# A change to a kernel

A Trainium2 kernel in raw Bass. Each change is traced through the code before it is run; then its result is given, and at the end why.

## The inputs

The reference program's inputs, by name, type and shape:

~~~text
x: float32 [384, 1024]
src: int32 [12288]
dst: int32 [12288]
edge_type_5: int32 [12288]
L0_gnn_edge_type_weights: float32 [4]
L0_gnn_wq: float32 [1024, 1024]
L0_gnn_bq: float32 [1024]
L0_gnn_wk: float32 [1024, 1024]
L0_gnn_bk: float32 [1024]
L0_gnn_wv: float32 [1024, 1024]
L0_gnn_bv: float32 [1024]
L0_gnn_wiq: float32 [1024, 1024]
L0_gnn_biq: float32 [1024]
L0_gnn_wik: float32 [1024, 1024]
L0_gnn_bik: float32 [1024]
L0_gnn_wiv: float32 [1024, 1024]
L0_gnn_biv: float32 [1024]
L0_gnn_wo: float32 [1024, 1024]
L0_gnn_bo: float32 [1024]
L0_mix_wq: float32 [1024, 1024]
L0_mix_wk: float32 [1024, 1024]
L0_mix_wv: float32 [1024, 1024]
L0_mix_wo: float32 [1024, 1024]
L0_mix_bo: float32 [1024]
L0_ffn_expert_sel: float32 [32, 1024]
L0_ffn_keys: float32 [32, 1024, 512]
L0_ffn_values: float32 [32, 512, 1024]
~~~

## The kernel

This version passes the check below. Parts that the changes do not touch are left out, as marked.

~~~python
from contextlib import ExitStack
import concourse.bass as bass
from concourse import mybir
F32 = mybir.dt.float32
FR = mybir.dt.float32r
F16 = mybir.dt.float16
I32 = mybir.dt.int32
U32 = mybir.dt.uint32
ACT = mybir.ActivationFunctionType
ALU = mybir.AluOpType
AX_X = mybir.AxisListType.X
P = 128
N = 384
NT = N // P
D = 1024
DC = D // P
H = 16
HD = D // H
E = 12288
EC = E // P
LAYERS = EC // 2
GROUPS = [0, 3, 1, 4, 2, 5]
GROUP = 16
FAR_EDGE = 1048576.0
NE = 32
ES = 512
EF = ES // P
TOPK = 4
HALF = 512
LANES = 64
SHARE = 32
WHOLE = NE // 2
FIXED = 8
LATE = NE - 4
SHARES_MAX = 44
TURNS_MAX = 1 + (SHARES_MAX + 3) // 4
SEATS = LATE + 4 * TURNS_MAX + 4
SLOTS = WHOLE + TURNS_MAX + 2
FAR = 4096.0
NOBODY = 2048.0
NEG = -1.0e30
EPS_LN = 1e-5
EPS_MIX = 1e-6
RAW = 4
SUB = 4
RING = 8
PTS = 4
PAIRS = H // 2
EARLY = 4
SPLIT_STEP = 8
STEPS = PAIRS * NT
XRING = 18
BLOCK = 4
LEAD = 3
BIAS_PIECES = 4
TABLE_AT = 6
MAGIC = 0x5F3759DF - 0x40000000 - 0x400000
PROJ = [("mq", "F"), ("mk", "T"), ("mv", "T"), ("v", "F"), ("mo", "T"), ("q", "F"), ("v2", "T"),
        ("k", "F"), ("q2", "F"), ("k2", "F"), ("o", "T")]
CHUNKS = 4 * len(PROJ)
SUBS = 2 * CHUNKS
COLS = ["bq", "bk", "bv", "biq", "bik"]
CONSTS_AT = [("ident", P), ("after", P), ("ones", P), ("pair", P), ("iota", N), ("layer", EC), ("own", 2 * NT), ("first", NE)]
N_CONST = 4
N_ROWS = 3
def plan_jobs():
# ... lines 67 to 70 left out
    jobs, bank, signalled, sub, at = {}, 0, 0, 0, 0
# ... lines 72 to 91 left out
def gps_layer_kernel(nc, x, edges, etw, W, cols, rows, selT, keys, values, C, xt_dram, out):
# ... lines 93 to 95 left out
    with ctx:
        def sb(name, shape, dt):
            return ctx.enter_context(nc.sbuf_tensor(name, shape, dt))
        def sem(name):
            return ctx.enter_context(nc.semaphore(name))
        arena0 = (nc.sbuf_base + 31) // 32 * 32
        arena = sb("arena", [P, 3 * 6144 + 3 * 3072 + 32 + NT * N + D + 16 * D], F32)
        def at(name, shape, dt, off):
            return nc.alloc_sbuf_tensor_at(name, shape, dt, offset=arena0 + off)
        KB = 1024
        A0, A1, A2, F0, F1, F2 = 0, 24 * KB, 48 * KB, 72 * KB, 84 * KB, 96 * KB
        MASK = 108 * KB + 128
        BIV = MASK + NT * N * 4
        RAW_AT = BIV + 4 * KB
        WH_AT, WL_AT = RAW_AT + 32 * KB, RAW_AT + 48 * KB
# ... lines 111 to 142 left out
        at_place, before = list(range(XRING)), {}
# ... lines 144 to 163 left out
        i8f = at("i8f", [P, NT, 8], F32, route + 3776)
        small = at("small", [P, 13, NE], F32, route + 4 * KB)
        pos_h = at("pos_h", [P, 2, NT * TOPK], F16, route + 6656)
        inslot_h = at("inslot_h", [P, NT, TOPK, SLOTS], F16, route + 7 * KB)
        slot1h_h = at("slot1h_h", [P, NT, TOPK, SLOTS], F16, route + 9 * KB)
        picked = at("picked", [P, NT, TOPK, NE], F32, route + 11 * KB)
        lane1h_h = at("lane1h_h", [P, NT * TOPK, P], F16, route + 13 * KB)
        cmp = at("cmp", [P, SEATS - NE, NE], F16, route)
        cmp_seat = at("cmp_seat", [P, NE, NE], F16, route + 10 * KB)
        lane1h = at("lane1h", [P, NT * TOPK, P], F32, F0 + 8 * KB)
        late_table = F2 + 8 * KB
        tabf = at("tabf", [P, SLOTS], F32, late_table)
        tokf = at("tokf", [P, SLOTS], F32, late_table + 128)
        lane_less = at("lane_less", [P, LANES], F32, late_table + 3 * KB)
        rank01 = at("rank01", [P, NT, 2], F32, late_table + 3 * KB + 256)
        stack = at("stack", [P, NE], F32, late_table + 3 * KB + 384)
        parts = [at(f"parts{t}", [P, P], F32, late_table + 2 * KB + 512 * (t % 2)) for t in range(NT)]
        gate01 = at("gate01", [P, 1], F32, late_table + 3 * KB + 320)
        pair0 = at("pair0", [P, NT, P], F32, A2 + 20 * KB)
        m8 = at("m8", [P, NT, 8], F32, late_table + 256)
        pos = at("pos", [P, 4, NT * TOPK], F32, late_table + 384)
        gidx = at("gidx", [P, SLOTS], I32, late_table + 576)
        slot1h = at("slot1h", [P, NT, TOPK, SLOTS], F32, late_table + 704)
        expert_of = at("expert_of", [P, SEATS], F32, late_table + 2240)
        slotx = at("slotx", [P, SEATS], I32, late_table + 2560)
        acc = sb("acc", [P, NT, D], F32)
        mask = at("mask", [P, NT, N], F32, MASK)
        etmp = sb("etmp", [P, 2, HALF], F32)
        xg = etmp[:, :, :].rearrange("p a b -> p (a b)")
        biv_b = at("biv_b", [P, D], F32, BIV)
        call = sb("c_all", [P, sum(w for _, w in CONSTS_AT)], F32)
        cst, width = {}, 0
# ... lines 196 to 199 left out
        plane = [nc.dram_tensor(f"plane{k}", (N * N, 1), F32).ap() for k in range(2)]
        key_dram = nc.dram_tensor("key_dram", (E, 1), F32).ap()
        plane_rows = [p.rearrange("(t p m) o -> p t (m o)", p=P, m=N) for p in plane]
        ident, after, ones = cst["ident"], cst["after"], cst["ones"]
# ... lines 204 to 222 left out
        banks = ctx.enter_context(nc.psum_tensor("ps", [P, 8, 512], F32))
        ps = [banks[:, b, :] for b in range(8)]
# ... lines 225 to 274 left out
        s_xt = sem("s_xt")
        s_xtt = sem("s_xtt")
        s_xtd = sem("s_xtd")
        s_r = sem("s_r")
        s_rv = sem("s_rv")
        s_xtc = sem("s_xtc")
        s_half = sem("s_half")
        s_zero = sem("s_zero")
        s_movable = sem("s_movable")
        s_lane = sem("s_lane")
        s_gate = sem("s_gate")
        s_mem = sem("s_mem")
        s_1h = sem("s_1h")
        s_token = sem("s_token")
        s_pair0 = sem("s_pair0")
        s_rank01 = sem("s_rank01")
        s_stack = sem("s_stack")
        s_part = sem("s_part")
        s_parted = sem("s_parted")
# ... lines 294 to 299 left out
        s_tab = sem("s_tab")
# ... lines 301 to 316 left out
        def nth_split(s):
            return s + 1
        def unit_masked(u):
            return jobs["k21"]["first"] + u + 1 if u < EARLY else att_free + u + 1
        def normed_by_act(u):
            return u % (2 * NT) == 2 * NT - 1
        elu_banks = []
        def head_rows(side):
            return slice(HD * side, HD * side + HD)
        def exps(act, u):
            act.wait_ge(s_free, unit_masked(u))
            if u >= RING:
                act.wait_ge(s_t, u - RING + 1)
            nc.scalar.activation(pr[:, u % RING, :], sm[:, u % RING, :], ACT.Exp, scale=-1.0, bias=mx[:, 1, u:u + 1],
                                 accum_out=mx[:, 2, u:u + 1]).then_inc(s_e, 1)
        def attention_act(act, split_out):
            def normed(u):
                act.wait_ge(s_rv_a, u // 2 + 1)
                nc.scalar.activation(pr[:, u % RING, :], pr[:, u % RING, :], ACT.Copy, scale=mx[:, 3, u:u + 1]).then_inc(s_pa, 1)
            def turned_even(i):
                hp, n = i // NT, i % NT
                act.wait_ge(s_t, 2 * i + 1)
                if hp >= 2:
                    act.wait_ge(s_pv, hp - 1)
                nc.scalar.activation(pT[:, 2 * (hp % 2), :, n * P:(n + 1) * P],
                                     ps[4 + 2 * i % 3][:, 0:N].rearrange("p (c n) -> p c n", n=P), ACT.Copy).then_inc(s_pt, 1)
            def pair_hi(hp):
                act.wait_ge(s_pv, hp + 1)
                nc.scalar.activation(mbh[:, hp, :], ps[7][:, 0:N], ACT.Copy).then_inc(s_oh_hi, 1)
            for i in range(STEPS + 6):
                if 0 <= i - 3 < STEPS:
# ... lines 348 to 357 left out
        def edge_values(link):
            typ = ef[:, 2, :]
            link(nc.vector.tensor_scalar(code[:, :], typ, 0.0, w4[:, 4, 0:1], ALU.is_equal, ALU.mult))
            for k in range(1, 4):
                link(nc.vector.tensor_scalar(junk[:, 0:EC], typ, float(k), w4[:, 4, k:k + 1], ALU.is_equal, ALU.mult))
                link(nc.vector.tensor_tensor(code[:, :], code[:, :], junk[:, 0:EC], ALU.add))
        def masked(dve, u):
            dve.wait_ge(s_s, u + 1)
            if u >= RING:
                dve.wait_ge(s_e, u - RING + 1)
            nc.vector.tensor_tensor_reduce(out=sm[:, u % RING, :], in0=ps[u % 4][:, 0:N], in1=mask[:, u // 2 % NT, :], scale=-float(HD) ** -0.5,
                                           scalar=3.0e38, op0=ALU.add, op1=ALU.min, accum_out=mx[:, 1, u:u + 1])\
                .then_inc(s_free, 1)
        def inverse(dve, i):
            dve.wait_ge(s_e, 2 * i + 2)
            nc.vector.reciprocal(mx[:, 3, 2 * i:2 * i + 2], mx[:, 2, 2 * i:2 * i + 2]).then_inc(s_rv_a, 1)
        def attention_dve(dve, split_out):
            def turned_odd(i):
                hp, n = i // NT, i % NT
                dve.wait_ge(s_t, 2 * i + 2)
                if hp >= 2:
                    dve.wait_ge(s_pv, hp - 1)
                nc.vector.tensor_copy(pT[:, 2 * (hp % 2) + 1, :, n * P:(n + 1) * P],
                                      ps[4 + (2 * i + 1) % 3][:, 0:N].rearrange("p (c n) -> p c n", n=P)).then_inc(s_pto, 1)
            def pair_lo(hp):
                dve.wait_ge(s_oh_hi, hp + 1)
                nc.vector.tensor_tensor(mbl[:, hp, :], ps[7][:, 0:N], mbh[:, hp, :].bitcast(F32), ALU.subtract).then_inc(s_o, 1)
            for i in range(STEPS + 6):
                if EARLY // 2 <= i < STEPS:
# ... lines 387 to 397 left out
        def attention_pool(pool):
            for i in range(STEPS):
                pool.wait_ge(s_rv_a, i + 1)
                for u in (2 * i, 2 * i + 1):
                    if normed_by_act(u):
                        continue
                    nc.gpsimd.tensor_scalar(pr[:, u % RING, :], pr[:, u % RING, :], mx[:, 3, u:u + 1], None, ALU.mult).then_inc(s_p, 1)
# ... lines 405 to 418 left out
            def turn(u):
                if normed_by_act(u):
                    pe.wait_ge(s_pa, u // (2 * NT) + 1)
                else:
                    pe.wait_ge(s_p, u + 1 - u // (2 * NT))
                if u >= 3:
                    pe.wait_ge((s_pto, s_pt)[u % 2], (u - 1) // 2)
                for c in range(NT):
                    last = nc.tensor.transpose(ps[4 + u % 3][:, c * P:(c + 1) * P], pr[:, u % RING, c * P:(c + 1) * P], ident[:, :])
                last.then_inc(s_t, 1)
            def values_of(hp):
                pe.wait_ge(s_pt, NT * hp + NT)
                pe.wait_ge(s_pto, NT * hp + NT)
                if hp >= 1:
                    pe.wait_ge(s_o, hp)
                for c in range(NT):
                    for side in range(2):
                        h = 2 * hp + side
                        last = nc.tensor.matmul(ps[7][head_rows(side), 0:N], v2[:, c, h * HD:(h + 1) * HD], pT[:, h % PTS, c, :],
                                                start=(c == 0), stop=(c == NT - 1))
                last.then_inc(s_pv, 1)
# ... lines 440 to 459 left out
        def bank_filled(eng, j, b):
            if b == j["banks"] - 1 and j["sub_end"] > j["sub"]:
                eng.wait_ge(s_used, j["sub_end"])
            else:
                eng.wait_ge(s_bank, j["signals"] + b + 1)
        def split_early(name):
            k = order.index(name)
            return k + 1 == len(order) or jobs[order[k + 1]]["kind"] is not None
        def load_done(c):
            return 16 * (c // RAW + 1)
        def ring_landed(c, j):
            return 16 * (loads_before[c] + 1) + 16 * j
        def spent(c):
            return before[c] // 2 + 1
        def keys_at(s):
            return 8 * s - 4 if s >= 2 else 8 * s
        def values_at(s):
            return 8 * s + 8 if s == 1 or 2 <= s < WHOLE - 1 else 4 if s == 0 else 8 * WHOLE - 4
# ... lines 478 to 495 left out
            def expert_chunks(src_ap, first_seat, c):
                e = [sp.value_load(slotx[0:1, q:q + 1], min_val=0, max_val=NE - 1) for q in (first_seat, first_seat + 1)]
                for half in range(2):
                    for side in range(2):
                        n = c + 2 * half + side
                        sp.wait_ge(s_spent, spent(n))
                        sp.dma_start(ring[at_place[n]], src_ap[bass.ds(e[side], 1), half].rearrange("a p k n -> p (a k) n"))\
                            .then_inc(s_ring[at_place[n]], 16)
            def rows_out(sp):
                for t in range(NT):
                    sp.wait_ge(s_xt, (1, 2, 4)[t])
                    sp.dma_start(xt_dram[t * P:(t + 1) * P, :], xt[:, t, :]).then_inc(s_xtd, 16)
# ... lines 508 to 562 left out
        def _(pool):
# ... lines 564 to 569 left out
            def rows_of_keys(k):
                g = GROUP * GROUPS[k]
                pool.dma_start(key_rows[k % 3][:, :], key_dram[g * P:(g + GROUP) * P, :].rearrange("e o -> o e").to_broadcast([P, GROUP * P]))\
                    .then_inc(s_rowk[k % 3], 16)
# ... lines 574 to 622 left out
            def pool_wait(s, value):
                pool.wait_ge(s, value)
                pool.sem_inc(s_seen, 1)
            def gather(s, p, count):
                nc.gpsimd.tensor_copy(gcol[p][:, :], gidx[:, bass.ds(s, 1)]).then_inc(s_pch, 1)
                pool_wait(s_pch, count)
                nc.gpsimd.indirect_dma_start(xg, None, xt_dram, bass.IndirectOffsetOnAxis(gcol[p][:, :].bitcast(U32), 0),
                                             bounds_check=N - 1, oob_is_err=False).then_inc(s_g[p], 16)
# ... lines 631 to 634 left out
            pool.wait_ge(s_pch, 1)
            pool.wait_ge(s_xtd, 16 * NT)
            pool.wait_ge(s_tab, 1)
            nc.gpsimd.indirect_dma_start(xg, None, xt_dram, bass.IndirectOffsetOnAxis(gidx[:, 1:2].bitcast(U32), 0),
                                         bounds_check=N - 1, oob_is_err=False).then_inc(s_g[1], 16)
# ... lines 640 to 653 left out
        def _(act):
            act.dma_start(call[:, 0:P], C["all"][:, 0:P]).then_inc(s_ident, 16)
            act.wait_ge(s_edges, 16)
            nc.scalar.activation(ef[:, 0:3, :], ei[:, :, :], ACT.Copy).then_inc(s_ef, 1)
            act.wait_ge(s_x[NT - 1], 16)
            act.dma_start(w4[:, 0, :], etw.to_broadcast([P, 4])).then_inc(s_const, 16)
            act.dma_start(call[:, P:], C["all"][:, P:]).then_inc(s_const, 16)
            act.dma_start(col[:, :, :], cols).then_inc(s_const, 16)
# ... lines 662 to 664 left out
            def link(ins):
                chain[0] += 1
                ins.then_inc(s_ach, 1)
                act.wait_ge(s_ach, chain[0])
            def split(upto):
                for s in range(done[0], min(upto, SUBS)):
                    c = s // 2
                    act.wait_ge(s_load[c % RAW], load_done(c))
                    if s >= SUB:
                        act.wait_ge(s_used, s - SUB + 1)
                    nc.scalar.activation(wh[:, s % SUB], raw[:, c % RAW, 2 * (s % 2):2 * (s % 2) + 2, :], ACT.Copy)\
                        .then_inc(s_hi, 1)
                done[0] = max(done[0], min(upto, SUBS))
            def bank_of(j, b):
                return ps[4 * j["set"] + b]
# ... lines 680 to 683 left out
            act.wait_ge(s_keyt, 1)
            nc.scalar.activation(key_t[0:EC, :], ps[0][0:EC, 0:P], ACT.Copy).then_inc(s_keyc, 1)
            split(1)
            act.wait_ge(s_shift, 1)
            nc.scalar.activation(xn[:, NT - 1, 0:HALF], acc[:, NT - 1, 0:HALF], ACT.Identity, scale=mv2[:, NT - 1, 2:3],
                                 bias=mv2[:, NT - 1, 3:4]).then_inc(s_xn_a, 1)
            for name in order:
# ... lines 691 to 703 left out
                if name == "o1":
                    for to, what in ((after_h, after), (ones_h, ones), (iota_h, cst["iota"][:, 0:P])):
                        nc.scalar.activation(to, what, ACT.Copy).then_inc(s_half, 1)
                    nc.scalar.activation(rank_of_lane.rearrange("p (h a b) -> p h a b", h=P // SHARE, b=BLOCK),
                                         cst["iota"][:, 0:P].rearrange("p (h b a) -> p h a b", h=P // SHARE, b=BLOCK), ACT.Copy).then_inc(s_half, 1)
                oh_ = int(name[-1]) if name[-1].isdigit() else 0
                for b in range(j["banks"]):
# ... lines 711 to 716 left out
                    if base in ("xT", "mT"):
                        bank_filled(act, j, b)
                        if name == "mT0" and b == 0:
                            act.wait_ge(s_bias, BIAS_PIECES * (NT + 1))
                            act.wait_ge(s_init, 16 * 3 * NT)
                        nc.scalar.activation((xnh if base == "xT" else mbh)[:, 4 * oh_ + b, :], pb[:, 0:N], ACT.Copy).then_inc(s_ahi, 1)
                    elif base in into:
                        bank_filled(act, j, b)
# ... lines 725 to 738 left out
            def turned_rows(t, half):
                act.wait_ge(s_xtt, 2 * t + half + 1)
                nc.scalar.activation(xtT[:, 4 * half:4 * half + 4, t * P:(t + 1) * P],
                                     ps[turn_banks[t][half]][:, :].rearrange("p (c t) -> p c t", t=P), ACT.Copy).then_inc(s_xtc, 1)
            def parts_out(t):
                act.wait_ge(s_part, t + 1)
                nc.scalar.activation(parts[t][:, :], ps[part_banks[t]][:, 0:P], ACT.Copy).then_inc(s_parted, 1)
            def gate_exp(t):
                act.wait_ge(s_r, t + 1)
                nc.scalar.activation(gates[:, t, :], ps[logit_banks[t]][:, NE * (t % 2):NE * (t % 2) + NE], ACT.Exp, scale=-1.0).then_inc(s_ra, 1)
# ... lines 749 to 758 left out
            parts_out(2)
            gate_exp(2)
            for half in range(2):
                act.wait_ge(s_first, half + 1)
                nc.scalar.activation(xgT[0][:, 4 * half:4 * half + 4, :], x_halves[half], ACT.Copy).then_inc(s_xa, 1)
            act.wait_ge(s_token, 1)
            act.wait_ge(s_in, 1)
            for t in range(NT):
                nc.scalar.activation(slot1h_h[:, t, :, :], inslot_h[:, t, :, :], ACT.Copy, scale=token[:, t:t + 1]).then_inc(s_1s, 1)
            act.wait_ge(s_xtd, 16 * NT)
            for t in range(NT):
                act.wait_ge(s_1h, t + 1)
                ks = slice(t * TOPK, (t + 1) * TOPK)
                nc.scalar.activation(lane1h[:, ks, :], lane1h_h[:, ks, :], ACT.Copy).then_inc(s_lane, 1)
            def x_evict(s, p):
                act.wait_ge(s_xT, s)
                nc.scalar.activation(xgT[p][:, 0:4, :], x_halves[0], ACT.Copy).then_inc(s_xa, 1)
            def h_evict(s, gate=None, shared=False):
                if shared:
                    act.wait_ge(s_spent, 4 * s + 2)
                else:
                    act.wait_ge(s_spent, (2, 6)[s] if isinstance(s, int) and s < 2 else 4 * s)
                nc.scalar.activation(hsb[:, :], ps[0][:, :], ACT.Relu, scale=tabf[:, bass.ds(s, 1)] if gate is None else gate).then_inc(s_h, 1)
            def hT_evict(s, p):
                act.wait_ge(s_hT, s + 1)
                nc.scalar.activation(hT[p][:, :, :], ps[1][:, :].rearrange("p (c t) -> p c t", t=P), ACT.Copy).then_inc(s_he, 1)
            def y_hi(s, v, first=False, after_last=0):
                act.wait_ge(s_spent, 3 + v if first else 4 * s + 5 + v - after_last)
                if not first:
                    act.wait_ge(s_put, 6 * s - 3 + 3 * v)
                nc.scalar.activation(yh[:, v, :], ps[4 + v], ACT.Copy).then_inc(s_yh, 1)
            def act_slot(s, p, first=False, x_ahead=True):
                h_evict(s + 1)
                if x_ahead:
                    x_evict(s + 2, p)
                hT_evict(s + 1, 1 - p)
                for v in range(2):
                    y_hi(s, v, first)
            act.wait_ge(s_first, 3)
            for side in range(2):
                half = slice(LANES * side, LANES * side + LANES)
                nc.scalar.activation(gate01[half, :], ps[1][half, 8 + side:9 + side], ACT.Copy).then_inc(s_gate0, 1)
            act.wait_ge(s_gate0, 2)
            h_evict(0, gate01[:, :])
            hT_evict(0, 0)
            act.wait_ge(s_slots, 1)
            y_hi(0, 0, first=True)
            x_evict(1, 1)
            y_hi(0, 1, first=True)
            act.wait_ge(s_gate, 2)
            h_evict(1)
            x_evict(2, 0)
            hT_evict(1, 1)
            act_slot(1, 1)
            with act.Fori(1, WHOLE // 2 - 1) as j:
                for p in range(2):
                    act_slot(2 * j + p, p)
            act_slot(WHOLE - 2, 0)
# ... lines 817 to 827 left out
        def _(dve):
            chain = [0]
            def link(ins):
                chain[0] += 1
                ins.then_inc(s_dch, 1)
                dve.wait_ge(s_dch, chain[0])
            done = [0]
            units = [0]
            def same_keys(u):
                k, c = u // 4, u % 4
                if c == 0:
                    dve.wait_ge(s_rowk[k % 3], 16 * (k // 3 + 1))
                for q in range(4 * c, 4 * c + 4):
                    g = GROUP * GROUPS[k] + q
                    link(nc.vector.scalar_tensor_tensor(junk[:, :], key_rows[k % 3][:, q * P:(q + 1) * P], ef[:, 3, g:g + 1],
                                                        after[:, :], ALU.is_equal, ALU.mult, accum_out=dup[:, g:g + 1]))
                if c == 3:
                    gs = slice(GROUP * GROUPS[k], GROUP * GROUPS[k] + GROUP)
                    nc.vector.scalar_tensor_tensor(idx[:, gs], dup[:, gs], FAR_EDGE, ef[:, 3, gs], ALU.mult, ALU.add).then_inc(s_idx, 1)
            def split(upto):
                for s in range(done[0], min(upto, SUBS)):
                    dve.wait_ge(s_hi, nth_split(s))
                    nc.vector.tensor_tensor(wl[:, s % SUB], raw[:, (s // 2) % RAW, 2 * (s % 2):2 * (s % 2) + 2, :],
                                            wh[:, s % SUB].bitcast(F32), ALU.subtract).then_inc(s_lo, 1)
                    if s >= jobs["mq1"]["sub_end"]:
                        for u in range(units[0], min(units[0] + (2 if s == jobs["mk0"]["sub_end"] else 1), 4 * len(GROUPS))):
                            same_keys(u)
                            units[0] += 1
                done[0] = max(done[0], min(upto, SUBS))
            def row_stats(t, k):
                link(nc.vector.bn_stats(stats[:, t, k, :], acc[:, t, k * 512:(k + 1) * 512]))
            def norms(t0, t1, out_tile, done_sem, parts):
# ... lines 860 to 872 left out
                for t in range(t0, t1):
                    for k in range(parts):
                        cs = slice(k * width, (k + 1) * width)
                        nc.vector.tensor_scalar(out_tile[:, t, cs], acc[:, t, cs], mv2[:, t, 0:1], mv2[:, t, 2:3],
                                                ALU.subtract, ALU.mult).then_inc(done_sem, 1)
            for t in range(NT):
                dve.wait_ge(s_x[t], 16)
# ... lines 880 to 888 left out
            link(nc.vector.scalar_tensor_tensor(root, rest, 1.5, root, ALU.add, ALU.mult))
            nc.vector.scalar_tensor_tensor(rest, mean, -1.0, root, ALU.mult, ALU.mult).then_inc(s_shift, 1)
            for t in range(NT - 1):
                nc.vector.tensor_scalar(xn[:, t, :], acc[:, t, :], mv2[:, t, 0:1], mv2[:, t, 2:3], ALU.subtract, ALU.mult).then_inc(s_xn, 1)
            nc.vector.tensor_scalar(xn[:, NT - 1, HALF:], acc[:, NT - 1, HALF:], mv2[:, NT - 1, 0:1], mv2[:, NT - 1, 2:3],
                                    ALU.subtract, ALU.mult).then_inc(s_xn, 1)
            def first_lo(kb, done_sem):
                dve.wait_ge(s_hi, nth_split(0))
                nc.vector.tensor_tensor(wl[:, 0, kb], raw[:, 0, kb, :], wh[:, 0, kb].bitcast(F32), ALU.subtract).then_inc(done_sem, 1)
            first_lo(0, s_lo_first)
            done[0] = 1
# ... lines 900 to 904 left out
            for name in order:
# ... lines 906 to 936 left out
                for b in range(j["banks"]):
# ... lines 938 to 946 left out
                    if base in ("xT", "mT"):
# ... lines 948 to 950 left out
                        nc.vector.tensor_tensor(lo[:, 4 * half + b, :], pb[:, 0:N], hi[:, 4 * half + b, :].bitcast(F32),
                                                ALU.subtract).then_inc(s_free, 1)
                    elif base in parts:
                        hi, lo = parts[base]
# ... lines 955 to 957 left out
                        nc.vector.scalar_tensor_tensor(lo[:, o, :], pb[:, 0:N], col[:, colno[bias_of[base]], o:o + 1],
                                                       hi[:, o, :].bitcast(F32), ALU.add, ALU.subtract).then_inc(s_free, 1)
                    elif base in ("mq", "mk"):
                        width = N if base == "mq" else HALF
# ... lines 962 to 1008 left out
                if name == "o0":
# ... lines 1010 to 1012 left out
                    link(nc.vector.tensor_scalar(lane_less.rearrange("p (g a b) -> p g a b", g=LANES // SHARE, b=BLOCK),
                                                 cst["iota"][:, 0:LANES].rearrange("p (g b a) -> p g a b", g=LANES // SHARE, b=BLOCK),
                                                 -float(LANES), None, ALU.add))
                    nc.vector.tensor_reduce(stack[:, :], ident.rearrange("p (q e) -> p e q", e=NE), AX_X, ALU.add).then_inc(s_stack, 1)
                    nc.vector.tensor_scalar(token, cst["own"][:, NT:2 * NT], NOBODY - FAR, None, ALU.add).then_inc(s_token, 1)
                if name == "o1":
                    dve.wait_ge(s_free, j["first"] + j["banks"] + att_units)
            rv = [0]
            def step(ins):
                rv[0] += 1
                ins.then_inc(s_rv, 1)
            def steps_done():
                dve.wait_ge(s_rv, rv[0])
            def rlink(ins):
                step(ins)
                steps_done()
            iota = cst["iota"]
            def four(a, inner):
                return a.to_broadcast([P, NT, TOPK, inner])
            def sigmoid(t0, t1):
                dve.wait_ge(s_ra, t1 + 1)
                rlink(nc.vector.tensor_scalar(gates[:, t0:t1, :], gates[:, t0:t1, :], 1.0, None, ALU.add))
                rlink(nc.vector.reciprocal(gates[:, t0:t1, :], gates[:, t0:t1, :]))
                for t in range(t0, t1):
                    step(nc.vector.max(m8[:, t, :], gates[:, t, :]))
                steps_done()
            def choose(t0, t1):
                for t in range(t0, t1):
                    step(nc.vector.max_index(i8[:, t, :], m8[:, t, :], gates[:, t, :]))
                steps_done()
                rlink(nc.vector.tensor_copy(i8f[:, t0:t1, :], i8[:, t0:t1, :]))
                rlink(nc.vector.tensor_tensor(oh[:, t0:t1, :, :], iota[:, None, None, 0:NE].to_broadcast([P, t1 - t0, TOPK, NE]),
                                              i8f[:, t0:t1, 0:TOPK, None].to_broadcast([P, t1 - t0, TOPK, NE]), ALU.is_equal))
                nc.vector.tensor_reduce(member[:, t0:t1, :], oh[:, t0:t1, :, :].rearrange("p t k e -> p t e k"), AX_X, ALU.max).then_inc(s_mem, t1 - t0)
            def lanes_of_pair0(t0, t1, made):
                dve.wait_ge(s_rank01, made)
                rlink(nc.vector.scalar_tensor_tensor(rank01[:, t0:t1, :], member[:, t0:t1, 0:2], -float(LANES),
                                                     ps[1][:, 2 * t0:2 * t1].rearrange("p (t h) -> p t h", h=2), ALU.mult, ALU.add))
                nc.vector.tensor_tensor(pair0[:, t0:t1, :].rearrange("p t (h r) -> p t h r", r=LANES),
                                        lane_less[:, None, None, :].to_broadcast([P, t1 - t0, 2, LANES]),
                                        rank01[:, t0:t1, :, None].to_broadcast([P, t1 - t0, 2, LANES]), ALU.is_equal).then_inc(s_pair0, 1)
            sigmoid(0, 2)
            choose(0, 2)
# ... lines 1056 to 1066 left out
            def tiles(row):
                return row[:, None, :].to_broadcast([P, NT, NE])
# ... lines 1069 to 1112 left out
            slot_h = pos_h[:, 1, :].rearrange("p (t k) -> p t k", k=TOPK)
            nc.vector.tensor_tensor(inslot_h[:, :, :, :], four(iota_h[:, None, None, 0:SLOTS], SLOTS), four(slot_h[:, :, :, None], SLOTS),
                                    ALU.is_equal).then_inc(s_in, 1)
            for t in range(NT):
                ks = slice(t * TOPK, (t + 1) * TOPK)
                nc.vector.tensor_tensor(lane1h_h[:, ks, :], rank_of_lane[:, None, :].to_broadcast([P, TOPK, P]),
                                        pos_h[:, 0, ks, None].to_broadcast([P, TOPK, P]), ALU.is_equal).then_inc(s_1h, 1)
            dve.wait_ge(s_r, NT + 3)
            nc.vector.tensor_scalar(gidx[:, :], ps[5][:, 0:SLOTS], -1.0, NOBODY, ALU.mult, ALU.add).then_inc(s_tab, 1)
            step(nc.vector.tensor_scalar(tokf[:, :], ps[5][:, 0:SLOTS], -1.0, NOBODY, ALU.mult, ALU.add))
            nc.vector.tensor_tensor(slot1h[:, :, :, :], inslot_h[:, :, :, :], four(m8[:, :, 0:TOPK, None], SLOTS), ALU.mult).then_inc(s_gate, 1)
            rlink(nc.vector.tensor_scalar(slots[:, :], mores[:, NE - 1:NE], 7.0, None, ALU.add))
            dve.wait_ge(s_first, 3)
            seats = iota[:, 0:NE, None].to_broadcast([P, NE, NE])
            step(nc.vector.tensor_tensor(cmp_seat[:, :, :], seat[:, None, :].to_broadcast([P, NE, NE]), seats, ALU.is_equal))
            step(nc.vector.tensor_tensor(cmp[:, :, :], mores[:, None, :].to_broadcast([P, SEATS - NE, NE]),
                                         iota[:, 0:SEATS - NE, None].to_broadcast([P, SEATS - NE, NE]), ALU.is_le))
            steps_done()
            step(nc.vector.tensor_tensor(cmp_seat[:, :, :], cmp_seat[:, :, :], iota[:, None, 0:NE].to_broadcast([P, NE, NE]), ALU.mult))
            step(nc.vector.tensor_reduce(expert_of[:, NE:SEATS], cmp[:, :, :], AX_X, ALU.add))
            steps_done()
            rlink(nc.vector.tensor_reduce(expert_of[:, 0:NE], cmp_seat[:, :, :], AX_X, ALU.add))
            rlink(nc.vector.tensor_scalar(slotx[:, :], expert_of[:, :], float(NE - 1), None, ALU.min))
            nc.vector.tensor_single_scalar(slots[:, :], slots[:, :], 2, ALU.logical_shift_right).then_inc(s_slots, 1)
            dve.wait_ge(s_slots, 1)
            def x_evict(s, p):
                dve.wait_ge(s_xT, s)
                nc.vector.tensor_copy(xgT[p][:, 4:8, :], x_halves[1]).then_inc(s_xd, 1)
            def place_of(s, p):
                nc.vector.tensor_scalar(place[p][:, :], iota[:, :], tokf[:, bass.ds(s, 1)], None, ALU.is_equal).then_inc(s_place, 1)
            def y_lo(s, v):
                dve.wait_ge(s_yh, 2 * s + v + 1)
                nc.vector.tensor_tensor(yl[:, v, :], ps[4 + v], yh[:, v, :].bitcast(F32), ALU.subtract).then_inc(s_yl, 1)
            def y_add(s, g, bank):
                dve.wait_ge(s_put, 6 * s + g + 1)
                rows_of = acc[:, g % NT, g // NT * HALF:(g // NT + 1) * HALF]
                nc.vector.tensor_tensor(rows_of, ps[bank], rows_of, ALU.add).then_inc(s_add, 1)
            def dve_slot(s, p, x_ahead=True):
                for g in range(6):
                    y_add(s - 1, g, put_banks[g])
                if x_ahead:
                    x_evict(s + 2, p)
                place_of(s, p)
                for v in range(2):
                    y_lo(s, v)
            dve.wait_ge(s_r, NT + 4)
            nc.vector.tensor_copy(tabf[:, :], ps[6][:, 0:SLOTS]).then_inc(s_gate, 1)
            place_of(0, 0)
            y_lo(0, 0)
            x_evict(1, 1)
            y_lo(0, 1)
            x_evict(2, 0)
            dve_slot(1, 1)
            with dve.Fori(1, WHOLE // 2 - 1) as j:
                for p in range(2):
                    dve_slot(2 * j + p, p)
            dve_slot(WHOLE - 2, 0)
            dve_slot(WHOLE - 1, 0, x_ahead=False)
            turns = dve.value_load(slots[0:1, 0:1], min_val=1, max_val=TURNS_MAX)
            with dve.Fori(0, turns) as i:
# ... lines 1173 to 1181 left out
        def _(pe):
            def mm3(o, ah, al, bh_, bl_, start, stop):
                nc.tensor.matmul(o, ah, bh_, start=start, stop=False)
                nc.tensor.matmul(o, ah, bl_, start=False, stop=False)
                return nc.tensor.matmul(o, al, bh_, start=False, stop=stop)
            def keep_turning(count):
                for _ in range(count):
                    nc.tensor.transpose(ps[7][:, 0:P], ident, ident)
            def keep_warm(count):
                for _ in range(count):
                    nc.tensor.matmul(ps[0][:, :], ones_h, after_h[:, None, :].to_broadcast([P, 4, P]), start=True, stop=True)
# ... lines 1193 to 1213 left out
            def mix_tile(t):
                j = jobs[f"mix{t}"]
                if t == 0:
                    pe.wait_ge(s_free, end["lin"])
                else:
                    pe.wait_ge(s_free, end[f"mix{t - 1}"])
                for c in range(DC):
                    to = ps[4 * j["set"] + c // 3]
                    last = nc.tensor.matmul(to[:, (c % 3) * (P + 2):(c % 3 + 1) * (P + 2)], mq[:, c, t * P:(t + 1) * P],
                                            kvks[:, c, :], start=True, stop=True)
                    if c % 3 == 2 or c == DC - 1:
                        last.then_inc(s_bank, 1)
# ... lines 1226 to 1235 left out
                    def turn_x(t, o):
                        return nc.tensor.transpose(ps[o][:, t * P:(t + 1) * P], xn[:, t, o * P:(o + 1) * P], ident)
# ... lines 1238 to 1337 left out
            def turn_rows(t, half):
                for b in range(4):
                    last = nc.tensor.transpose(ps[turn_banks[t][half]][:, b * P:(b + 1) * P], xt[:, t, (4 * half + b) * P:(4 * half + b + 1) * P],
                                               ident[:, :])
                last.then_inc(s_xtt, 1)
            def logit_parts(t):
                for c in range(0, DC, 4):
                    pe.wait_ge(s_xtc, 2 * t + c // 4 + 1)
                    for q in range(4):
                        last = nc.tensor.matmul(ps[part_banks[t]][NE * q:NE * q + NE, 0:P], sel[:, c + q, :], xtT[:, c + q, t * P:(t + 1) * P],
                                                start=(c == 0), stop=(c == DC - 4))
                last.then_inc(s_part, 1)
            def logits(t):
                pe.wait_ge(s_parted, t + 1)
                pe.wait_ge(s_stack, 1)
                col0 = NE * (t % 2)
                nc.tensor.matmul(ps[logit_banks[t]][:, col0:col0 + NE], parts[t][:, :], stack[:, :], start=True, stop=True).then_inc(s_r, 1)
            pe.wait_ge(s_free, o1_done)
            for t in range(2):
# ... lines 1357 to 1374 left out
            nc.tensor.matmul(ps[1][:, 2:4], ones_h, member[:, 0, 0:2], start=True, stop=False)
            nc.tensor.matmul(ps[1][:, 2:4], after_h, member[:, 1, 0:2], start=False, stop=True).then_inc(s_rank01, 1)
            logits(2)
            keep_warm(2)
# ... lines 1379 to 1382 left out
            def tokens_of_pair0(t):
                for c in range(DC):
                    last = nc.tensor.matmul(x_halves[c // 4][:, c % 4, :], xt[:, t, c * P:(c + 1) * P], pair0[:, t, :],
                                            start=False, stop=(t == NT - 1 and c % 4 == 3))
                    if t == NT - 1 and c % 4 == 3:
                        last.then_inc(s_first, 1)
# ... lines 1389 to 1408 left out
            def token_table():
                for q in range(NT * TOPK):
                    if q % TOPK == 0:
                        pe.wait_ge(s_1s, q // TOPK + 1)
                        pe.wait_ge(s_1h, q // TOPK + 1)
                    last = nc.tensor.matmul(ps[5][:, 0:SLOTS], lane1h_h[:, q, :], slot1h_h[:, q // TOPK, q % TOPK, :],
                                            start=(q == 0), stop=(q == NT * TOPK - 1))
                last.then_inc(s_r, 1)
            def gate_table():
                pe.wait_ge(s_lane, NT)
                pe.wait_ge(s_gate, 1)
                for q in range(NT * TOPK):
                    last = nc.tensor.matmul(ps[6][:, 0:SLOTS], lane1h[:, q, :], slot1h[:, q // TOPK, q % TOPK, :],
                                            start=(q == 0), stop=(q == NT * TOPK - 1))
                last.then_inc(s_r, 1)
            def two_experts(c, to, what, k, kc, first, fin):
                for side in range(2):
                    half = slice(LANES * side, LANES * side + LANES)
                    if kc == 0:
                        pe.wait_ge(s_ring[at_place[c + side]], ring_landed(c + side, 0))
                    last = nc.tensor.matmul(to[half, :], what[:, k, half], ring[at_place[c + side]][:, kc, :], start=first, stop=fin)
                if kc == 3:
                    last.then_inc(s_spent, 1)
            def shared(places, to, what, half, i, first, fin):
                for k in range(4):
                    for q in range(4):
                        n = places[q] + 2 * half
                        lanes = slice(SHARE * q, SHARE * q + SHARE)
                        if k == 0:
                            pe.wait_ge(s_ring[at_place[n]], ring_landed(n, i))
                        last = nc.tensor.matmul(to[lanes, :], what[:, k, lanes], ring[at_place[n]][:, k, :],
                                                start=(first and k == 0), stop=(fin and k == 3))
                last.then_inc(s_spent, 1)
# ... lines 1442 to 1455 left out
            def put(s, g, p, bank):
                v, t = g // NT, g % NT
                if g == 0:
                    pe.wait_ge(s_place, s + 1)
                if t == 0:
                    pe.wait_ge(s_yl, 2 * s + v + 1)
                to = place[p][:, t * P:(t + 1) * P]
                nc.tensor.matmul(ps[bank], to, yh[:, v, :], start=True, stop=False)
                nc.tensor.matmul(ps[bank], to, yl[:, v, :], start=False, stop=True).then_inc(s_put, 1)
            def put_block(s, p, where=put_banks):
                for g in range(6):
                    if g in (0, 1) and (not isinstance(s, int) or s >= 1):
                        pe.wait_ge(s_add, 6 * s - 1 + g)
                    if g >= 4:
                        pe.wait_ge(s_add, 6 * s - 3 + g)
                    put(s, g, p, where[g])
            def do_keys(s, p):
                if isinstance(s, int) and s == 0:
                    pe.wait_ge(s_xa, 1)
                else:
                    pe.wait_ge(s_xa, s + 2)
                    pe.wait_ge(s_h, s)
                for k in range(DC):
                    if k == DC // 2:
                        if isinstance(s, int) and s == 0:
                            pe.wait_ge(s_xa, 2)
                        else:
                            pe.wait_ge(s_xd, s)
                    if k == TABLE_AT and isinstance(s, int) and s == 0:
                        token_table()
                    two_experts(keys_at(s) + 2 * (k // 4), ps[0], xgT[p], k, k % 4, k == 0, k == DC - 1)
            def do_values(s, p, v):
                if v == 0:
                    pe.wait_ge(s_he, s + 1)
                if not isinstance(s, int) or s >= 1:
                    pe.wait_ge(s_add, 6 * s - 3 + v)
                for k in range(EF):
                    two_experts(values_at(s) + 2 * v, ps[4 + v], hT[p], k, k, k == 0, k == EF - 1)
            def x_T(s, p, landed):
                pe.wait_ge(s_g[p], landed)
                pe.wait_ge(s_xa, s + 1)
                if not isinstance(s, int) or s >= 2:
                    pe.wait_ge(s_xd, s - 1)
                for b in range(DC):
                    last = nc.tensor.transpose(ps[2 + b // 4][:, (b % 4) * P:(b % 4 + 1) * P], xg[:, b * P:(b + 1) * P], ident[:, :])
                last.then_inc(s_xT, 1)
            def h_T(s):
                pe.wait_ge(s_h, s + 1)
                if not isinstance(s, int) or s >= 1:
                    pe.wait_ge(s_he, s)
                for b in range(EF):
                    last = nc.tensor.transpose(ps[1][:, b * P:(b + 1) * P], hsb[:, b * P:(b + 1) * P], ident[:, :])
                last.then_inc(s_hT, 1)
            def pe_slot(s, p):
                do_keys(s + 1, 1 - p)
                put_block(s - 1, 1 - p)
                x_T(s + 2, p, 16 * ((s + 3) // 2))
                h_T(s + 1)
                for v in range(2):
                    do_values(s, p, v)
            do_keys(0, 0)
            gate_table()
            h_T(0)
            do_values(0, 0, 0)
            x_T(1, 1, 16)
            do_values(0, 0, 1)
            do_keys(1, 1)
            x_T(2, 0, 16)
            h_T(1)
            for s in range(1, WHOLE - 1):
                pe_slot(s, s % 2)
            put_block(WHOLE - 2, 0)
            for v in range(2):
                do_values(WHOLE - 1, 1, v)
            pe.wait_ge(s_slots, 1)
# ... lines 1531 to 1534 left out
def kernel(**inputs):
# ... lines 1536 to 1541 left out
    def given(name, a):
        a = _np.ascontiguousarray(a)
        arrays["in_" + name] = a
        return nc.dram_tensor("in_" + name, a.shape, _mybir.dt.from_np(a.dtype), kind="ExternalInput").ap()
    a = {k: _np.asarray(v) for k, v in inputs.items()}
    def edge_layout(v):
        return v.reshape(EC, P).T
    def weight_layout(w):
        return w.T.reshape(2, 4, P, 2, HALF).transpose(3, 0, 2, 1, 4).reshape(4, P, 4, HALF)
# ... lines 1551 to 1553 left out
    W = {n: given("w_" + n, weight_layout(a[names[n]])) for n, _ in PROJ}
# ... lines 1555 to 1562 left out
    consts = {
        "ident": _np.eye(P), "after": p[None, :] > p[:, None], "ones": _np.ones((P, P)),
        "pair": (p[None, :] // HD) == (p[:, None] // HD), "iota": _np.tile(_np.arange(N), (P, 1)),
        "layer": _np.tile(4 * (_np.arange(EC) % LAYERS) + 32, (P, 1)), "own": _np.concatenate([tok, FAR - tok], axis=1),
        "first": _np.tile(P * _np.arange(NE), (P, 1)),
    }
    C = {"all": given("c_all", _np.concatenate([_np.asarray(consts[n]).astype(f4) for n, _ in CONSTS_AT], axis=1))}
    C["iotah"] = given("c_iotah", consts["iota"].astype(_np.float16))
    xt_dram = nc.dram_tensor("xt_dram", (N, D), F32).ap()
    out = nc.dram_tensor("out_dram", (N, D), F32, kind="ExternalOutput").ap()
# ... lines 1573 to 1578 left out
~~~

## The check

Each version is built for the chip and then run in the instruction-level simulator with its race detector on. The run must end, and the outputs must be finite and agree with the reference within bounds. A version can fail by a data race, a semaphore race, a deadlock, NaN or inf, wrong values, a read of memory that it has not written, or a refusal by the build. The simulator fills memory that was never written with NaN and refuses most reads of bytes that still belong to an earlier tile.

## Change 1, to the kernel above

~~~diff
--- before.py
+++ after.py
@@ -4,6 +4,7 @@
 F32 = mybir.dt.float32
 FR = mybir.dt.float32r
 F16 = mybir.dt.float16
+BF = mybir.dt.bfloat16
 I32 = mybir.dt.int32
 U32 = mybir.dt.uint32
 ACT = mybir.ActivationFunctionType
@@ -54,6 +55,7 @@
 LEAD = 3
 BIAS_PIECES = 4
 TABLE_AT = 6
+GATE_PARTS = 3
 MAGIC = 0x5F3759DF - 0x40000000 - 0x400000
 PROJ = [("mq", "F"), ("mk", "T"), ("mv", "T"), ("v", "F"), ("mo", "T"), ("q", "F"), ("v2", "T"),
         ("k", "F"), ("q2", "F"), ("k2", "F"), ("o", "T")]
@@ -170,7 +172,7 @@
         lane1h_h = at("lane1h_h", [P, NT * TOPK, P], F16, route + 13 * KB)
         cmp = at("cmp", [P, SEATS - NE, NE], F16, route)
         cmp_seat = at("cmp_seat", [P, NE, NE], F16, route + 10 * KB)
-        lane1h = at("lane1h", [P, NT * TOPK, P], F32, F0 + 8 * KB)
+        gate_parts = at("gate_parts", [P, NT * TOPK, GATE_PARTS, SLOTS], BF, F0 + 8 * KB)
         late_table = F2 + 8 * KB
         tabf = at("tabf", [P, SLOTS], F32, late_table)
         tokf = at("tokf", [P, SLOTS], F32, late_table + 128)
@@ -183,7 +185,8 @@
         m8 = at("m8", [P, NT, 8], F32, late_table + 256)
         pos = at("pos", [P, 4, NT * TOPK], F32, late_table + 384)
         gidx = at("gidx", [P, SLOTS], I32, late_table + 576)
-        slot1h = at("slot1h", [P, NT, TOPK, SLOTS], F32, late_table + 704)
+        gate_rest = at("gate_rest", [P, 2, NT * TOPK], F32, late_table + 704)
+        gate_bf = at("gate_bf", [P, NT * TOPK, GATE_PARTS], BF, late_table + 832)
         expert_of = at("expert_of", [P, SEATS], F32, late_table + 2240)
         slotx = at("slotx", [P, SEATS], I32, late_table + 2560)
         acc = sb("acc", [P, NT, D], F32)
@@ -281,7 +284,6 @@
         s_half = sem("s_half")
         s_zero = sem("s_zero")
         s_movable = sem("s_movable")
-        s_lane = sem("s_lane")
         s_gate = sem("s_gate")
         s_mem = sem("s_mem")
         s_1h = sem("s_1h")
@@ -765,11 +767,6 @@
             act.wait_ge(s_in, 1)
             for t in range(NT):
                 nc.scalar.activation(slot1h_h[:, t, :, :], inslot_h[:, t, :, :], ACT.Copy, scale=token[:, t:t + 1]).then_inc(s_1s, 1)
-            act.wait_ge(s_xtd, 16 * NT)
-            for t in range(NT):
-                act.wait_ge(s_1h, t + 1)
-                ks = slice(t * TOPK, (t + 1) * TOPK)
-                nc.scalar.activation(lane1h[:, ks, :], lane1h_h[:, ks, :], ACT.Copy).then_inc(s_lane, 1)
             def x_evict(s, p):
                 act.wait_ge(s_xT, s)
                 nc.scalar.activation(xgT[p][:, 0:4, :], x_halves[0], ACT.Copy).then_inc(s_xa, 1)
@@ -803,8 +800,9 @@
             hT_evict(0, 0)
             act.wait_ge(s_slots, 1)
             y_hi(0, 0, first=True)
+            act.wait_ge(s_gate, 1)
+            y_hi(0, 1, first=True)
             x_evict(1, 1)
-            y_hi(0, 1, first=True)
             act.wait_ge(s_gate, 2)
             h_evict(1)
             x_evict(2, 0)
@@ -1120,7 +1118,6 @@
             dve.wait_ge(s_r, NT + 3)
             nc.vector.tensor_scalar(gidx[:, :], ps[5][:, 0:SLOTS], -1.0, NOBODY, ALU.mult, ALU.add).then_inc(s_tab, 1)
             step(nc.vector.tensor_scalar(tokf[:, :], ps[5][:, 0:SLOTS], -1.0, NOBODY, ALU.mult, ALU.add))
-            nc.vector.tensor_tensor(slot1h[:, :, :, :], inslot_h[:, :, :, :], four(m8[:, :, 0:TOPK, None], SLOTS), ALU.mult).then_inc(s_gate, 1)
             rlink(nc.vector.tensor_scalar(slots[:, :], mores[:, NE - 1:NE], 7.0, None, ALU.add))
             dve.wait_ge(s_first, 3)
             seats = iota[:, 0:NE, None].to_broadcast([P, NE, NE])
@@ -1135,6 +1132,18 @@
             rlink(nc.vector.tensor_scalar(slotx[:, :], expert_of[:, :], float(NE - 1), None, ALU.min))
             nc.vector.tensor_single_scalar(slots[:, :], slots[:, :], 2, ALU.logical_shift_right).then_inc(s_slots, 1)
             dve.wait_ge(s_slots, 1)
+            top = m8[:, :, 0:TOPK]
+            rest = [gate_rest[:, k, :].rearrange("p (t k) -> p t k", k=TOPK) for k in range(2)]
+            part = [gate_bf[:, :, k].rearrange("p (t k) -> p t k", k=TOPK) for k in range(GATE_PARTS)]
+            rlink(nc.vector.tensor_copy(part[0], top))
+            rlink(nc.vector.tensor_tensor(rest[0], top, part[0], ALU.subtract))
+            rlink(nc.vector.tensor_copy(part[1], rest[0]))
+            rlink(nc.vector.tensor_tensor(rest[1], rest[0], part[1], ALU.subtract))
+            rlink(nc.vector.tensor_copy(part[2], rest[1]))
+            dve.wait_ge(s_xtd, 16 * NT)
+            nc.vector.tensor_tensor(gate_parts[:, :, :, :],
+                                    inslot_h.rearrange("p t k s -> p (t k) s")[:, :, None, :].to_broadcast([P, NT * TOPK, GATE_PARTS, SLOTS]),
+                                    gate_bf[:, :, :, None].to_broadcast([P, NT * TOPK, GATE_PARTS, SLOTS]), ALU.mult).then_inc(s_gate, 1)
             def x_evict(s, p):
                 dve.wait_ge(s_xT, s)
                 nc.vector.tensor_copy(xgT[p][:, 4:8, :], x_halves[1]).then_inc(s_xd, 1)
@@ -1155,12 +1164,13 @@
                 place_of(s, p)
                 for v in range(2):
                     y_lo(s, v)
+            y_lo(0, 0)
+            y_lo(0, 1)
+            x_evict(1, 1)
             dve.wait_ge(s_r, NT + 4)
-            nc.vector.tensor_copy(tabf[:, :], ps[6][:, 0:SLOTS]).then_inc(s_gate, 1)
+            nc.vector.tensor_reduce(tabf[:, :], ps[6][:, 0:GATE_PARTS * SLOTS].rearrange("p (r s) -> p s r", s=SLOTS), AX_X, ALU.add)\
+                .then_inc(s_gate, 1)
             place_of(0, 0)
-            y_lo(0, 0)
-            x_evict(1, 1)
-            y_lo(0, 1)
             x_evict(2, 0)
             dve_slot(1, 1)
             with dve.Fori(1, WHOLE // 2 - 1) as j:
@@ -1415,10 +1425,9 @@
                                             start=(q == 0), stop=(q == NT * TOPK - 1))
                 last.then_inc(s_r, 1)
             def gate_table():
-                pe.wait_ge(s_lane, NT)
                 pe.wait_ge(s_gate, 1)
                 for q in range(NT * TOPK):
-                    last = nc.tensor.matmul(ps[6][:, 0:SLOTS], lane1h[:, q, :], slot1h[:, q // TOPK, q % TOPK, :],
+                    last = nc.tensor.matmul(ps[6][:, 0:GATE_PARTS * SLOTS], lane1h_h[:, q, :], gate_parts[:, q, :, :].rearrange("p r s -> p (r s)"),
                                             start=(q == 0), stop=(q == NT * TOPK - 1))
                 last.then_inc(s_r, 1)
             def two_experts(c, to, what, k, kc, first, fin):
@@ -1514,11 +1523,11 @@
                 for v in range(2):
                     do_values(s, p, v)
             do_keys(0, 0)
+            h_T(0)
+            for v in range(2):
+                do_values(0, 0, v)
             gate_table()
-            h_T(0)
-            do_values(0, 0, 0)
             x_T(1, 1, 16)
-            do_values(0, 0, 1)
             do_keys(1, 1)
             x_T(2, 0, 16)
             h_T(1)
~~~

### Trace

**1. The diff, hunk by hunk.**
- `BF` and `GATE_PARTS = 3` are added.
- `lane1h` (F32, `F0 + 8 * KB`) becomes `gate_parts` [P, 12, 3, SLOTS] bf16.
- `slot1h` becomes `gate_rest` (`late_table + 704`) and `gate_bf` (`late_table + 832`).
- `s_lane` goes, with the ACT copies and their waits on `s_xtd` and `s_1h`.
- ACT: `y_hi(0, 1)` moves ahead of `x_evict(1, 1)`, behind a new wait for `s_gate` 1.
- DVE: the `slot1h` product goes. The gate split follows `s_slots`, and its product increments `s_gate`.
- DVE: both `y_lo(0, v)` and `x_evict(1, 1)` move ahead of the `s_r` wait. `tabf` becomes a reduce over `ps[6]`.
- PE: `gate_table` drops its `s_lane` wait, reads fp16 and bf16, and writes 90 columns of `ps[6]`.
- PE order becomes `do_keys(0)`, `h_T(0)`, `do_values(0,0,0)`, `do_values(0,0,1)`, `gate_table`, `x_T(1)`.

**2. Sizes.** TURNS_MAX = 1 + 47 // 4 = 12 and SLOTS = 16 + 12 + 2 = 30. `gate_parts` takes 12·3·30·2 = 2160 bytes, inside the 6144 bytes of the old `lane1h`. `gate_rest` occupies late offsets 704 to 800 and `gate_bf` 832 to 904. Both lie inside the old `slot1h` (704 to 2144), and `gidx` ends at 696. The PSUM output is 90 fp32, or 360 bytes, within one 2 KiB bank.

**3. Does the three-way split keep the gate?** `part[0]` is the bf16 rounding of the gate, `part[1]` that of the remainder, and `part[2]` that of the second remainder. Three 8-bit significands cover fp32's 24 bits. A one-hot times a bf16 part is exact. The reduce `"p (r s) -> p s r"` with s = 30 sums columns s, 30+s and 60+s. The `rlink` calls order each split step after the one before, so the values hold.

**4. Operands.** `gate_parts` is viewed as P, 12, 3, 30, and both inputs are broadcast to that shape. The matmul pairs an fp16 stationary operand with a bf16 moving one. The Trainium skill does not say that two 16-bit dtypes may not be paired, so this stays a small doubt. `tabf` reads one PSUM input on DVE, which is legal.

**5. Who frees `F0 + 8 * KB` before `gate_parts` is written?** DVE has passed `dve.wait_ge(s_first, 3)`. `s_first` counts the `tokens_of_pair0` matmuls that read `xt`; matmuls complete in order. The new `dve.wait_ge(s_xtd, 16 * NT)` waits for all three row stores. Both kinds of `xt` reader are covered.

**6. Route buffers read later.** `inslot_h` covers route 7168 to 7888. `cmp` covers 0 to 48·32·2 = 3072, and `cmp_seat` 10240 to 12288. `lane1h_h` starts at 13312. The comparisons do not touch the masks. The new ACT wait on `s_gate` 1 orders `yh[:, 1]` after the `inslot_h` read. The addresses of `yh`, `yl`, `hT` and `place` are in left-out lines, so their overlap with these cannot be settled.

**7. Counts and cycles.** `do_keys(0)` brings `s_spent` to 2, `do_values(0,0,0)` to 3 and `do_values(0,0,1)` to 4. `y_hi(0,0)` and `y_hi(0,1)` wait for 3 and 4. DVE raises `s_gate` to 1 before its `y_lo` waits, so ACT can run `y_hi(0,1)` and PE can run `gate_table`. That raises `s_r` to 7. `x_T(1)` then gives `s_xT` 1, and DVE runs `x_evict(1,1)`, `tabf` and `s_gate` 2, after which `h_evict(1)` goes. There is no cycle. `s_gate` is incremented by DVE only, in order.

**8. Bank 6.** DVE reduces `ps[6]` after `s_r` 7. Until then and during the read, PE's next work is `x_T` (banks 2 and 3), keys (bank 0) and `h_T` (bank 1). `put_block(0)` waits on `s_place` 1, whose increment follows the reduce in DVE's strict FIFO. Bank 6 is safe.

**9. Bank 5.** `token_table()` writes `ps[5][:, 0:SLOTS]` at k = 6 of `do_keys(0)` and brings `s_r` to NT + 3 = 6. DVE then reads that bank twice: `gidx[:, :], ps[5][:, 0:SLOTS]` with `s_tab`, and `tokf[:, :], ps[5][:, 0:SLOTS]` with a `step` on `s_rv`. `do_values(0, 0, 1)` writes `ps[4 + v]` = `ps[5]`, all 512 columns, with start set. What puts it after those reads?

Before the change, two things did. `gate_table` waited for `s_gate` 1, incremented by the DVE product issued after `tokf` on a strict FIFO. `x_T(1, 1, 16)` waited for `s_g[1]`, whose gather waited for `s_tab`. Both stood ahead of `do_values(0, 0, 1)` on PE.

**10. The same path after the change.** After `token_table`, PE runs keys k = 6 and 7. There `kc` is 2 and 3, so neither waits on the ring. `h_T(0)` waits for `s_h` 1. That comes from `h_evict(0)`, behind `s_first` 3, `s_gate0` 2 and `s_spent` 2, and none of these comes from a DVE instruction after the table. `do_values(0,0,0)` waits for `s_he` 1, given by `hT_evict(0, 0)`, which waits only for `s_hT`. For s = 0 the `s_add` wait is skipped.

`do_values(0,0,1)` adds only ring waits, for chunks values_at(0) + 2 + side = 6 and 7. These belong to slot 0, the pair whose tokens are chosen by `pair0` without the token table. Their first loads are in left-out lines, but no printed line ties them to `s_tab` or to `s_rv`. `y_hi(0,0)` waits for `s_slots`, yet PE does not wait for `s_yh` here.

**11. What that permits.** PE may write bank 5 while DVE still reads `gidx` or `tokf` from it. The Trainium skill's PSUM page states that a TensorE write and a VectorE read in one bank and quadrant at once collide, so the accesses need a semaphore. ACT's path through h and hT takes time, so the values may well come out right in the simulated timing. No increment after the reads reaches PE before the write, though, and a race detector checks for that ordering.

**12. Bank 4.** `do_values(0,0,0)` writes bank 4 after the same waits as before, except for `gate_table`'s. No printed late reader of bank 4 appears; the logit and part banks are in left-out lines, and their results feed the table itself.

**13. Weighing.** The size, value, count and bank 6 checks close. The route overlays and the fp16 with bf16 pair remain small doubts. The leading finding is `ps[5]`: moving `gate_table` and `x_T(1)` behind `do_values(0, 0, 1)` removes both orderings between DVE's token-table reads and PE's overwrite. The forecast is a data race on that bank, unless a left-out load of chunks 6 and 7 carries the ordering.

Verdict before the run: it fails with a data race (chance of passing: 17 in 100).

### Result

The version failed with a data race.

~~~text
PsumBankConflict: PSUM bank conflict (core 0): PE WRITE(ps) and the earlier DVE READ(ps) both use PSUM bank 5, partitions 0-31, and nothing orders them: the earlier instruction is DVE instruction #608 and engine PE is only synchronized with DVE instructions through #606.
Prior Instruction I-4259 : DVE TensorScalarPtr out=[dt.float32@tokf_122_set:[[30, 128], [1, 30]]] in=[dt.float32@ps_set+2560:[[4096, 128], [1, 30]], -1, 2048] op0=AluOpType.mult reverse0=False op1=AluOpType.add reverse1=False apply_transpose=False is_tensor_scalar_addr=False is_scalar_tensor_tensor=False is_tensor_tensor_scan=False negate_second_output=False  update:S[s_rv]++1
Current Instruction I-7430 :  PE Matmult wait:S[s_ring6]>=16 out=[dt.float32@ps_set+2560:[[4096, 64], [1, 512]]] in=[dt.float32@ring6_83_set:[[2048, 128], [1, 512]], dt.float32@hT0_95_set:[[512, 128], [1, 64]]] start_tensor_calc=True stop_tensor_calc=False tile_size=(128, 64) tile_position=(0, 0) 
~~~

## Trying a fix

Steps 9 to 11 found this: I-4259, DVE #608, is the `tokf` read; I-7430 is `do_values(0, 0, 1)` writing bank 5, with PE synchronized only through #606. PE needs a count given after both reads; `s_tab`, moved to the second read, supplies it earliest.

~~~diff
--- before.py
+++ after.py
@@ -1117,6 +1117,6 @@
                                         pos_h[:, 0, ks, None].to_broadcast([P, TOPK, P]), ALU.is_equal).then_inc(s_1h, 1)
             dve.wait_ge(s_r, NT + 3)
+            step(nc.vector.tensor_scalar(tokf[:, :], ps[5][:, 0:SLOTS], -1.0, NOBODY, ALU.mult, ALU.add))
             nc.vector.tensor_scalar(gidx[:, :], ps[5][:, 0:SLOTS], -1.0, NOBODY, ALU.mult, ALU.add).then_inc(s_tab, 1)
-            step(nc.vector.tensor_scalar(tokf[:, :], ps[5][:, 0:SLOTS], -1.0, NOBODY, ALU.mult, ALU.add))
             rlink(nc.vector.tensor_scalar(slots[:, :], mores[:, NE - 1:NE], 7.0, None, ALU.add))
             dve.wait_ge(s_first, 3)
@@ -1525,4 +1525,5 @@
             do_keys(0, 0)
             h_T(0)
+            pe.wait_ge(s_tab, 1)
             for v in range(2):
                 do_values(0, 0, v)
~~~

`s_tab` now follows both bank 5 reads in DVE order, and PE waits for it before either value block. The reads need only `token_table`, already issued by PE, so no cycle arises; counts and space stay. The remaining risk is a hidden overlay: `y_lo(0, 0)` and `y_lo(0, 1)` now precede the wait for `gate_table`, which reads `lane1h_h`, and the address of `yl` is left out. A pass is likelier than not. Chance of passing: 77 in 100.

The patched version passed the check.

The run confirms that one `s_tab` count covers both bank 5 reads, and that the `yl` overlay left open by the forecast raises no fault in the check; the patched version was not run on a chip. The patch cures the fault. It orders slightly more than this fault needs: only `do_values(0, 0, 1)` needs the wait, yet `do_values(0, 0, 0)` waits too, and the gather's `gidx` now follows `tokf`.

## Why change 1 failed

The rule comes from the message and from the Trainium skill's PSUM page: a TensorE write and a VectorE read of one bank and quadrant must be ordered by a semaphore. Before the change the `s_gate` wait in `gate_table()` gave that order; change 1 moved that call behind `do_values(0, 0, 1)`. A run on a chip could go wrong in two ways: if the write overlaps the reads, the page reports an error and wrong data, and if the write lands first, the reads take its values instead of the table. Neither was tried on a chip.

The trace in hindsight. The forecast was right; steps 9 to 11 decided it. Step 9 overstates one guard: of "those reads" it says "two things did". The gather waits for `s_tab` 1, which in the kernel before the patch only the `gidx` instruction increments, so the `x_T` path covered `gidx` alone; only `s_gate` covered `tokf`. Step 5 does not name `turn_rows`, which also reads `xt`, but its conclusion stands: `turn_rows` is earlier on PE, so the `s_first` wait covers it. Its account of `s_first` is short: `tokens_of_pair0` prints two increments, and the third is left out, on which step 10 leans as well. Steps 6, 10 and 12 name left-out lines. Step 5 rests on one as well, since the address of `xt` is not printed. The patched version keeps the fp16 with bf16 matmul, the route overlays and the chunk 6 and 7 loads, so the check accepts them; the chip is not settled.

To carry over. When a PE call is moved ahead of another, list every wait that the overtaken call held, and for each access by another engine that must come before the moved call in the same PSUM bank and quadrant find an increment, made by that access or by a later compute instruction or drain on its engine, that PE still waits for, directly or through another engine, before the moved call.
